# A change to a kernel

A Trainium2 kernel in raw Bass. Each change is traced through the code before it is run; then its result is given, and at the end why.

## The inputs

The reference program's inputs, by name, type and shape:

~~~text
x: float32 [64, 256, 256]
ctx_768: float32 [64, 120, 192]
L0_xattn_Wq: float32 [256, 256]
L0_xattn_Wk: float32 [192, 256]
L0_xattn_Wv: float32 [192, 256]
L0_xattn_Wo: float32 [256, 256]
L0_xattn_bo: float32 [256]
L0_ffn_ln1_g: float32 [256]
L0_ffn_ln1_b: float32 [256]
L0_ffn_w1: float32 [1024, 256]
L0_ffn_b1: float32 [1024]
L0_ffn_ln2_g: float32 [1024]
L0_ffn_ln2_b: float32 [1024]
L0_ffn_w2: float32 [256, 1024]
L0_ffn_b2: float32 [256]
~~~

## The kernel

This version passes the check below. Parts that the changes do not touch are left out, as marked.

~~~python
from contextlib import ExitStack
import numpy as np
import concourse.bass as bass
from concourse import mybir
P = 128
ALU = mybir.AluOpType
ACT = mybir.ActivationFunctionType
AX = mybir.AxisListType
F32 = mybir.dt.float32
F16 = mybir.dt.float16
BF16 = mybir.dt.bfloat16
HEADS = 8
LN_EPS = 1e-5
QMAX = 127.0
CLIP = 1e-5
MAGIC = 12582912.0
HALF_ONE = 1536.0
SUM_SCALE = 1.0 / 64.0
MAGIC_H = MAGIC + float(0x6600)
def live(b, n):
    return not isinstance(b, int) or 0 <= b < n
# ... lines 22 to 24 left out
def steps(eng, first, last, skew_first, skew_last, body, unroll=2, aside={}):
# ... lines 26 to 37 left out
def xattn_ffn(nc, KV, x, x_t, ctx_t_in, wq, wk, wv, wo, bo, ln1_g, ln1_b, w1, b1, ln2_g, ln2_b, w2, b2, out):
    NB, ROWS, D = x.shape
    KP = ctx_t_in.shape[3]
    F = w1.shape[2]
    T = ROWS // P
    C = D // P
    FC = F // P
# ... lines 45 to 52 left out
    with ExitStack() as ctx:
        def sb(name, shape, dt=F32, scope=ctx):
            return scope.enter_context(nc.sbuf_tensor(name, shape, dt))
        def sem(name):
            return ctx.enter_context(nc.semaphore(name))
        banks = ctx.enter_context(nc.psum_tensor("banks", [P, 8, 512], F32))
        bank = [banks[:, n, :] for n in range(4)]
# ... lines 60 to 80 left out
        w2_t = sb("w2_t", [P, FC, D], BF16)
# ... lines 82 to 91 left out
        h_dq = sb("h_dq", [P, NB, T])
# ... lines 93 to 210 left out
        w2_sum = sb("w2_sum", [P, D], BF16)
        neg_one = sb("neg_one", [P, P], F16)
        g_sum = sb("g_sum", [P, 2, T])
        g_nm = sb("g_nm", [P, 2, T])
# ... lines 215 to 218 left out
        g_inv = sb("g_inv", [P, 2, T])
        g_qs = sb("g_qs", [P, 2, T])
# ... lines 221 to 235 left out
        gelu_done = sem("gelu_done")
        gnm_done = sem("gnm_done")
        ssq_done = sem("ssq_done")
        gve_done = sem("gve_done")
        gr_done = sem("gr_done")
        g_centred = sem("g_centred")
        g_affine = sem("g_affine")
        g_maxed = sem("g_maxed")
        floor_set = sem("floor_set")
        g_inverted = sem("g_inverted")
        gqs_done = sem("gqs_done")
        gdq_done = sem("gdq_done")
        gq_done = sem("gq_done")
        gt_ps = sem("gt_ps")
        gt_done = sem("gt_done")
        y2_ps = sem("y2_ps")
        out_done = sem("out_done")
# ... lines 253 to 258 stand in the diff
        last_out = sem("last_out")
        last_stored = sem("last_stored")
        w_abs = sb("w_abs", [P, 2, 2])
        w_inv = sb("w_inv", [P, 2])
        early_mem = ExitStack()
        x_in = sb("x_in", [P, 2, T, D], scope=early_mem)
        xt = sb("xt", [P, 2, C, ROWS], scope=early_mem)
        x_sq = sb("x_sq", [P, 2, T, D], BF16, scope=early_mem)
        x1_sq = sb("x1_sq", [P, 2, T, D], BF16, scope=early_mem)
        r_bc = sb("r_bc", [P, 2, ROWS], scope=early_mem)
        ctx_t = sb("ctx_t", [P, 2, 2, KP], scope=early_mem)
        w1_raw = sb("w1_raw", [P, C, F], scope=early_mem)
        w2_raw = sb("w2_raw", [P, FC, D], scope=early_mem)
        b1_cols = sb("b1_cols", [P, F // P], scope=early_mem)
        b1_part = sb("b1_part", [P, 3, F // P], BF16, scope=early_mem)
        wq_sb = sb("wq_sb", [P, C, D], scope=early_mem)
# ... lines 275 to 277 left out
        g2_bc = sb("g2_bc", [P, F], scope=ffn_mem)
        b2n_bc = sb("b2n_bc", [P, F], scope=ffn_mem)
        bias_st = sb("bias_st", [P, 2, P], BF16, scope=ffn_mem)
        g = sb("g", [P, 2, T, F], scope=ffn_mem)
        gn_low = sb("gn_low", [P, 2, T, F + 4], scope=ffn_mem)
# ... lines 283 to 286 left out
        v_sb = sb("v_sb", [KV, 4, D], scope=late_mem)
        o_raw = sb("o_raw", [P, 2, C, ROWS], scope=late_mem)
        late_mem.close()
        res = sb("res", [P, 4, T, D], scope=ffn_mem)
        g_t = sb("g_t", [P, T, FC, P], F16, scope=ffn_mem)
        g_t_last = sb("g_t_last", [P, T, FC, P], F16, scope=ffn_mem)
        g_dev = sb("g_dev", [P, T, F], BF16, scope=ffn_mem)
        gn_high = sb("gn_high", [P, 2, T, F + 4], scope=ffn_mem)
        gn_rows = [gn_low[:, 0, :, :], gn_low[:, 1, :, :], gn_high[:, 0, :, :], gn_high[:, 1, :, :]]
        gn = [a[:, :, 0:F] for a in gn_rows]
        gn_floor = [a[:, :, F:F + 1] for a in gn_rows]
        gn_floored = [a[:, :, 0:F + 1] for a in gn_rows]
        gn_half = [a.bitcast(F16) for a in gn_rows]
        gt_p = banks[:, 0:T, :].bitcast(F16).rearrange("p t (f n) -> p t f n", n=P)
        gt_words = banks[:, 0:T, :]
        y2_last = [bank[3][:, 0:D], pair_a[:, 0, 0:D]]
        g_t_last_words = g_t_last[:, :, :, :].rearrange("p t f n -> p t (f n)").bitcast(F32)
        g_t_words = g_t[:, :, :, :].rearrange("p t f n -> p t (f n)").bitcast(F32)
        y2_p = bank[2].rearrange("p (t n) -> p t n", t=T)
        y2_tiles = [y2_p[:, t, :] for t in range(T)]
        biast_p = bank[3][:, 512 - P:512]
        u_p = [pair_a.rearrange("p a n -> p (a n)"), pair_b.rearrange("p a n -> p (a n)")]
# ... lines 309 to 315 left out
        with nc.Block() as block:
            @block.sync
            def _(sp):
                def load_rows():
                    for dst, src in ((g1_bc, ln1_g), (b1n_bc, ln1_b), (b2_bc, b2)):
                        sp.dma_start(dst[:, :], src.rearrange("(a n) -> a n", a=1).to_broadcast([P, D])).then_inc(rows_load, 16)
# ... lines 322 to 337 left out
                def load_last():
                    sp.dma_start(wo_sb[:, :, :], wo.rearrange("(c p) n -> p c n", p=P)).then_inc(s_load, 16)
                    sp.dma_start(bo_bc[:, :], bo.rearrange("(a n) -> a n", a=1).to_broadcast([P, D])).then_inc(s_load, 16)
                def load_gains():
                    sp.wait_ge(x_ssq, NB * T)
                    for dst, src in ((g2_bc, ln2_g), (b2n_bc, ln2_b)):
                        sp.wait_ge(kvq_ps, NB)
                        sp.dma_start(dst[:, :], src.rearrange("(a n) -> a n", a=1).to_broadcast([P, F])).then_inc(gains_loaded, 16)
# ... lines 346 to 358 left out
                def attn(i, n):
# ... lines 360 to 374 left out
                    if live(b, NB) and not (isinstance(b, int) and b == 0):
                        after(sp, q_done, b - 1)
                        sp.wait_ge(r_stored[p], i * 8 + 16 + 8 * p)
                        sp.dma_start(r_bc[:, p, :], r_rows[b].rearrange("(a n) -> a n", a=1).to_broadcast([P, ROWS])).then_inc(r_loaded[p], 16)
# ... lines 379 to 403 left out
            def _(pool):
# ... lines 405 to 432 left out
                def round_weight(n):
                    m, raw = weight_part(n)
                    pool.wait_ge(mean_done, 2)
                    pool.tensor_scalar(raw, raw, w_inv[:, m:m + 1], MAGIC, ALU.mult, ALU.add).then_inc(w_rounded, 1)
# ... lines 437 to 442 left out
                def split_scales(m):
# ... lines 444 to 448 left out
                    pool.tensor_copy(bias_row[:, v, :, 0:3], h_inv[:, v, :].unsqueeze(3).to_broadcast([P, n, T, 3])).then_inc(split_chain, 1)
# ... lines 450 to 452 left out
                    pool.tensor_copy(bias_row[:, v, :, 3:5], h_res[:, v, :].unsqueeze(3).to_broadcast([P, n, T, 2])).then_inc(split_chain, 1)
# ... lines 454 to 461 left out
                def add_bo(b, r):
                    pool.wait_ge(xr_loaded[r], (b - r) * 4 + 16)
                    pool.tensor_tensor(xr[:, r, :, :], xr[:, r, :, :], bo_bc[:, :].unsqueeze(1).to_broadcast([P, T, D]),
                                       ALU.add).then_inc(xr_done, 1)
                def add_b2(b, r):
                    pool.wait_ge(h_centred, b + 1)
                    pool.tensor_tensor(xr[:, r, :, :], xr[:, r, :, :], b2_bc[:, :].unsqueeze(1).to_broadcast([P, T, D]),
                                       ALU.add).then_inc(b2_done, 1)
# ... lines 470 to 477 left out
                def scale_rows(b, m):
                    after(pool, h_affine, b - 1)
                    pool.wait_ge(x1_ssq, b * T + T)
                    pool.tensor_tensor(f_ve[:, m, :], f_ssq[:, m, :], var_mul[:, :], ALU.mult).then_inc(f_ve_done, 1)
                    pool.wait_ge(f_ve_done, 2 * b + 1)
                    pool.tensor_tensor(f_ve[:, m, :], f_ve[:, m, :], var_add[:, :], ALU.add).then_inc(f_ve_done, 1)
                    pool.wait_ge(f_ve_done, 2 * b + 2)
                    pool.tensor_tensor(f_r[:, m, :], f_ve[:, m, :], neg_half[:, 0:T], ALU.pow).then_inc(f_r_done, 1)
                def attn(i, n):
# ... lines 487 to 491 left out
                    if live(b, NB):
                        pool.wait_ge(x_ssq, b * T + T)
                        pool.tensor_tensor(x_var[:, q, :], x_dev[:, q, :], inv_d3[:, :], ALU.mult).then_inc(r_chain, 1)
                        pool.wait_ge(r_chain, b * 2 + 1)
                        pool.tensor_tensor(x_ve[:, q, :], x_var[:, q, :], eps_t[:, :], ALU.add).then_inc(r_chain, 1)
# ... lines 497 to 514 left out
                def store(b, r):
                    pool.wait_ge(out_done, b * T + T)
                    pool.dma_start(out[b].rearrange("(t p) n -> p t n", p=P), res[:, r, :, :],
                                   accum_op=ALU.add).then_inc(stored[r], 16)
                def out_scale(b, r):
                    pool.tensor_tensor(g_dq[:, r, :], g_max[:, r, :], w_out[:, 0:1].to_broadcast([P, T]),
                                       ALU.mult).then_inc(gdq_done, 1)
                def quantise_rows(t, r):
                    p = r % 2
                    pool.tensor_scalar(gn[r][:, t, :], gn[r][:, t, :], g_qs[:, p, t:t + 1], MAGIC_H,
                                       ALU.mult, ALU.add).then_inc(gq_done, 1)
                def ffn(j, n):
# ... lines 527 to 529 left out
                    if live(b, NB):
                        if live(j, NB):
                            pool.wait_ge(g_affine, j * T + T)
                        pool.wait_ge(gqs_done, b + 1)
                        if isinstance(j, int) and j == 1:
                            pool.wait_ge(w_out_done, 1)
                        out_scale(b, r3)
# ... lines 537 to 539 left out
                    if live(b, NB):
                        after(pool, g_affine, j * T)
# ... lines 542 to 544 left out
                    if live(b, NB):
                        store(b, r)
# ... lines 547 to 562 left out
                quantise(NB - 2, 2)
                add_b2(NB - 1, 3)
                ffn(2, 2)
                quantise(NB - 1, 3)
                for r in range(4):
# ... lines 568 to 585 stand in the diff
            def _(dve):
                dve.memset(ones[:, :], 1.0).then_inc(s_const, 1)
                dve.memset(neg_one[:, :], -HALF_ONE).then_inc(s_const, 1)
                dve.memset(sum_sel[:, :, :], 0.0).then_inc(s_sel, 1)
                dve.memset(nm_part[:, :, :], 0.0).then_inc(s_sel, 1)
# ... lines 591 to 595 left out
                for c in range(C):
                    dve.scalar_tensor_tensor(out=wq_c[:, c, :], in0=bank[1][:, 0:D], scalar=-1.0 / D, in1=wq_sb[:, c, :],
                                             op0=ALU.mult, op1=ALU.add).then_inc(wq_centred, 1)
                dve.wait_ge(s_id, 2)
                dve.wait_ge(r_done, 1)
                dve.tensor_tensor(r_diag[:, :, :], ident_h[:, :].unsqueeze(2).to_broadcast([P, P, T]),
                                  x_r[:, 0, :].unsqueeze(1).to_broadcast([P, P, T]), ALU.mult).then_inc(r_spread, 1)
                dve.wait_ge(s_map, 5)
                dve.tensor_reduce(head_row[:, :], head_map[:, :, :, :], AX.XY, ALU.add).then_inc(s_head, 1)
                dve.tensor_reduce(part_sign[:, :], part_sel[:, :], AX.X, ALU.add).then_inc(s_head, 1)
                dve.tensor_reduce(block_row[:, :], head_map[:, :, :, :].rearrange("p c j b -> p b c j"), AX.XY, ALU.add).then_inc(s_head, 1)
                dve.wait_ge(s_head, 3)
                dve.tensor_copy(head_sel[:, :, :], head_row[:, :].unsqueeze(2).to_broadcast([P, C, KP])).then_inc(s_head, 1)
# ... lines 609 to 612 left out
                def mean_magnitude():
                    dve.wait_ge(mag_sum, 1)
                    dve.tensor_scalar(w_mean[:, :], bank[1][:, 0:2], 1.0 / (F * D), CLIP, ALU.mult, ALU.max).then_inc(mean_done, 1)
                    dve.wait_ge(mean_done, 1)
                    dve.reciprocal(w_inv[:, :], w_mean[:, :]).then_inc(mean_done, 1)
                    dve.tensor_scalar(w_out[:, :], w_mean[:, 1:2], 1.0 / QMAX, None, ALU.mult).then_inc(w_out_done, 1)
# ... lines 619 to 627 left out
                def invert_scales(n):
                    v = slice(SPLIT[n], SPLIT[n + 1])
                    if n == 2:
                        dve.wait_ge(hq_done, SPLIT[n + 1])
                        dve.tensor_scalar(h_dq[:, v, :], h_dq[:, v, :], w_mean[:, 0:1], None, ALU.mult).then_inc(scale_done, 1)
                    dve.wait_ge(scale_done, n + 1)
                    dve.reciprocal(h_inv[:, v, :], h_dq[:, v, :]).then_inc(scale_inv, 1)
                def split_last():
# ... lines 636 to 638 left out
                    dve.tensor_copy(bias_row[:, v, :, 0:3], h_inv[:, v, :].unsqueeze(3).to_broadcast([P, n, T, 3])).then_inc(last_split, 1)
# ... lines 640 to 642 left out
                    dve.tensor_copy(bias_row[:, v, :, 3:5], h_res[:, v, :].unsqueeze(3).to_broadcast([P, n, T, 2])).then_inc(last_split, 1)
# ... lines 644 to 655 left out
                def smallest(b, turned_maxima):
# ... lines 657 to 660 left out
                    dve.tensor_tensor(nm_t[:, :, :], nm_row[:, :].unsqueeze(1).to_broadcast([P, RB, 32]),
                                      block_sel[:, :].unsqueeze(2).to_broadcast([P, RB, 32]), ALU.mult).then_inc(nmt_done, 1)
                def attn(i, n):
# ... lines 664 to 678 left out
                    if live(b, NB):
                        dve.wait_ge(xr_done, b + 1)
                        dve.wait_ge(y_ps, b + 1)
                        dve.tensor_tensor(xr[:, r2, :, :], y_p, xr[:, r2, :, :], ALU.add).then_inc(x1_done, 1)
                    b = i - 1
                    if live(b, NB):
                        after(dve, spread_ps, b - 1)
                        dve.wait_ge(hi_done, b + 1)
                        dve.scalar_tensor_tensor(out=inv_part[:, q, :], in0=inv_hi[:, q, :], scalar=part_sign[:, 0:1],
                                                 in1=inv_sum[:, q, :], op0=ALU.mult, op1=ALU.add).then_inc(split_done, 1)
                    b = i - 3
                    if live(b, NB):
                        after(dve, hq_cast, b - 3)
                        dve.wait_ge(x1_ssq, b * T + T)
                        for t in range(T):
                            last = dve.scalar_tensor_tensor(out=h[:, r1, t, :], in0=xr[:, r1, t, :],
                                                            scalar=f_mean[:, q, t:t + 1], in1=g1_bc[:, :],
                                                            op0=ALU.subtract, op1=ALU.mult)
# ... lines 697 to 699 left out
                        for t in range(T):
                            last = dve.scalar_tensor_tensor(out=h[:, r1, t, :], in0=h[:, r1, t, :],
                                                            scalar=f_r[:, q, t:t + 1], in1=b1n_bc[:, :],
                                                            op0=ALU.mult, op1=ALU.add)
# ... lines 704 to 709 left out
                        dve.tensor_scalar(h_cl[:, q, :], h_max[:, q, :], CLIP, 1.0 / QMAX,
                                          ALU.max, ALU.mult).then_inc(h_clipped, 1)
# ... lines 712 to 714 left out
                    if live(b, NB):
                        after(dve, raw_ps, b - 1)
                        if isinstance(b, int) and b == 0:
# ... lines 718 to 721 left out
                        dve.tensor_tensor(q_t[:, p, :, :].rearrange("p m (t n) -> p m t n", t=T),
                                          q_p.rearrange("p m (t n) -> p m t n", t=T),
                                          r_bc[:, p, :].rearrange("p (n t) -> p t n", t=T).unsqueeze(1).to_broadcast([P, C, T, P]),
                                          ALU.mult).then_inc(q_done, 1)
                    b = i - 1
                    if live(b, NB):
# ... lines 728 to 730 left out
                        dve.tensor_tensor(o_t[:, q, :, :], spread_p, o_raw[:, q, :, :], ALU.mult).then_inc(on_done, 1)
                def invert_largest(j, n):
                    p = n % 2
                    after(dve, gqs_done, j - 1)
                    dve.wait_ge(g_maxed, j + 1)
                    dve.reciprocal(g_inv[:, p, :], g_max[:, n, :]).then_inc(g_inverted, 1)
                def centre(j, n):
# ... lines 738 to 747 stand in the diff
                def ffn(j, n, centred=False):
                    p = n % 2
                    if not centred:
                        centre(j, n)
                    dve.wait_ge(gr_done, j + 1)
                    for t in range(T):
                        dve.wait_ge(g_centred, j * T + t + 1)
                        dve.scalar_tensor_tensor(out=gn[n][:, t, :], in0=gn[n][:, t, :], scalar=g_r[:, p, t:t + 1],
                                                 in1=b2n_bc[:, :], op0=ALU.mult, op1=ALU.add).then_inc(g_affine, 1)
                    if isinstance(j, int) and j < 4:
                        dve.wait_ge(floor_set, j + 1)
                    after(dve, gdq_done, j - 3)
                    dve.wait_ge(g_affine, j * T + T)
                    dve.tensor_reduce(g_max[:, n, :], gn_floored[n], AX.X, ALU.max,
                                      apply_absolute_value=True).then_inc(g_maxed, 1)
                    if isinstance(j, int) and (j < 4 or j == NB - 1):
                        invert_largest(j, n)
                def add_y(b, r):
                    dve.wait_ge(xr_done, b + 1)
                    dve.wait_ge(y_ps, b + 1)
                    dve.tensor_tensor(xr[:, r, :, :], y_p, xr[:, r, :, :], ALU.add).then_inc(x1_done, 1)
# ... lines 769 to 773 left out
                def split(b, r):
# ... lines 775 to 777 left out
                    dve.scalar_tensor_tensor(out=inv_part[:, p, :], in0=inv_hi[:, p, :], scalar=part_sign[:, 0:1],
                                             in1=inv_sum[:, p, :], op0=ALU.mult, op1=ALU.add).then_inc(split_done, 1)
                def weigh(b, r):
# ... lines 781 to 784 left out
                    dve.tensor_tensor(o_t[:, p, :, :], spread_p, o_raw[:, p, :, :], ALU.mult).then_inc(on_done, 1)
                def statistics(b, r):
# ... lines 787 to 796 left out
                    dve.tensor_scalar(f_ve[:, p, :], f_mv[:, p, :, 1], 1.0 + LN_EPS, LN_EPS * LN_EPS,
                                      ALU.mult, ALU.add).then_inc(last_ve, 1)
                def centre_h(b, r, mean):
                    p = r % 2
                    dve.wait_ge(hq_cast, b - 3)
                    for t in range(T):
                        last = dve.scalar_tensor_tensor(out=h[:, r, t, :], in0=xr[:, r, t, :],
                                                        scalar=mean[t], in1=g1_bc[:, :],
                                                        op0=ALU.subtract, op1=ALU.mult)
                    last.then_inc(h_centred, 1)
                def affine_h(b, r):
# ... lines 808 to 810 left out
                    for t in range(T):
                        last = dve.scalar_tensor_tensor(out=h[:, r, t, :], in0=h[:, r, t, :],
                                                        scalar=f_r[:, p, t:t + 1], in1=b1n_bc[:, :],
                                                        op0=ALU.mult, op1=ALU.add)
# ... lines 815 to 820 left out
                    dve.tensor_scalar(h_cl[:, p, :], h_max[:, p, :], CLIP, 1.0 / QMAX,
                                      ALU.max, ALU.mult).then_inc(h_clipped, 1)
# ... lines 823 to 841 left out
                statistics(NB - 1, 3)
                centre_h(NB - 1, 3, [f_mv[:, 1, t, 0:1] for t in range(T)])
                ffn(2, 2)
                affine_h(NB - 1, 3)
                ffn(3, 3)
# ... lines 847 to 852 stand in the diff
                    dve.wait_ge(g_centred, (NB - 1) * T + t + 1)
                    dve.scalar_tensor_tensor(out=gn[3][:, t, :], in0=gn[3][:, t, :], scalar=g_r[:, 1, t:t + 1],
                                             in1=b2n_bc[:, :], op0=ALU.mult, op1=ALU.add).then_inc(g_affine, 1)
                dve.wait_ge(gdq_done, NB - 4)
                dve.wait_ge(gqs_done, NB - 2)
                dve.wait_ge(gq_done, (NB - 2) * T)
                for t in range(T):
                    dve.wait_ge(g_affine, (NB - 1) * T + t + 1)
                    dve.tensor_reduce(g_max[:, 3, t:t + 1], gn_floored[3][:, t, :], AX.X, ALU.max,
                                      apply_absolute_value=True).then_inc(last_max, 1)
                    dve.wait_ge(last_max, t + 1)
                    dve.reciprocal(g_inv[:, 1, t:t + 1], g_max[:, 3, t:t + 1]).then_inc(last_inv, 1)
# ... lines 865 to 871 stand in the diff
                dve.wait_ge(b2_done, NB)
                dve.wait_ge(stored[2], (NB - 4) * 4)
                dve.wait_ge(y2_ps, NB - 1)
                dve.wait_ge(gdq_done, NB)
                for t in range(T):
                    add_residual(NB - 2, t, 2, y2_tiles)
                dve.wait_ge(stored[3], (NB - 4) * 4)
                for t in range(T):
                    dve.wait_ge(last_y, t + 1)
                    add_residual(NB - 1, t, 3, y2_last)
            @block.scalar
            def _(act):
# ... lines 884 to 888 left out
                def place_weight(n):
                    m, part = n // 2, n % 2
                    raw, wt = ((w1_raw, w1_t), (w2_raw, w2_t))[m]
                    cols = slice(part * C * F // 2, (part + 1) * C * F // 2)
                    act.wait_ge(w_clamped, n + 1)
                    act.activation(wt[:, :, :].rearrange("p a n -> p (a n)")[:, cols],
                                   raw[:, :, :].rearrange("p a n -> p (a n)")[:, cols], ACT.Copy, bias=-MAGIC).then_inc(tern_done, 1)
                def magnitude(n):
                    m, part = n // 2, n % 2
                    raw, wt = ((w1_raw, w1_t), (w2_raw, w2_t))[m]
                    cols = slice(part * C * F // 2, (part + 1) * C * F // 2)
# ... lines 900 to 904 left out
                def scale_rows(n):
# ... lines 906 to 908 left out
                    act.activation(h_dq[:, v, :], h_dq[:, v, :], ACT.Copy, scale=w_mean[:, 0:1]).then_inc(scale_done, 1)
                aside[NB - 8] = lambda: scale_rows(0)
                aside[NB - 7] = lambda: scale_rows(1)
                def cast_rows(b, r):
                    act.wait_ge(hq_done, b + 1)
                    after(act, turned[r], (b - r) * 4)
                    act.activation(hq[:, r, :, :], h[:, r, :, :], ACT.Copy, bias=-MAGIC).then_inc(hq_cast, 1)
# ... lines 916 to 926 left out
                def copy_o(b, p):
                    after(act, on_done, b - 1)
                    act.wait_ge(o_ps, b + 1)
                    act.activation(o_raw[:, p, :, :], o_p, ACT.Copy).then_inc(o_done, 1)
                def high_half(b, p):
                    after(act, split_done, b - 1)
                    act.wait_ge(inv_done, b + 1)
                    act.activation(inv_hi[:, p, :], inv_sum[:, p, :], ACT.Copy).then_inc(hi_done, 1)
                def exponentials(b, p, banks_):
                    after(act, sum_ps, b - 1)
                    act.wait_ge(sc_ps, b + 1)
                    for j in banks_:
                        act.activation(probs[:, p, j, :, :], sc_p[0:KV, j, :, :], ACT.Exp, scale=SCALE).then_inc(probs_done, 1)
                def copy_keys_values(b, p, r):
# ... lines 941 to 943 left out
                    act.activation(k_t[:, p, :, :], k_p, ACT.Copy).then_inc(k_done, 1)
                    after(act, o_ps, b - 3)
                    act.activation(v_sb[:, r, :], v_p, ACT.Copy).then_inc(v_done, 1)
                def copy_first_scales():
                    act.wait_ge(r_spread_ps, 1)
                    act.activation(r_bc[:, 0, :], r_first_p, ACT.Copy).then_inc(r_first, 1)
                aside[-3] = copy_first_scales
                def attn(i, n):
# ... lines 952 to 954 left out
                    if isinstance(i, int) and i == 0:
# ... lines 956 to 961 left out
                    if live(b, NB):
                        after(act, r_chain, 2 * b - 3)
                        act.wait_ge(x_loaded[p], (b - p) * 8 + 16)
                        for t in range(T):
                            act.activation(x_sq[:, p, t, :], x_in[:, p, t, :], ACT.Copy,
                                           accum_out=x_sum[:, p, t:t + 1]).then_inc(x_summed, 1)
                        for t in range(T):
                            act.wait_ge(x_summed, b * T + t + 1)
                            act.activation(x_sq[:, p, t, :], x_in[:, p, t, :], ACT.Square, scale=-float(D),
                                           bias=x_sum[:, p, t:t + 1], accum_out=x_dev[:, p, t:t + 1]).then_inc(x_ssq, 1)
                    if isinstance(i, int) and i == NB - 1:
                        bias_turned(0, 0)
                    if live(i - 1, NB):
                        high_half(i - 1, q)
                    if live(i, NB) and not (isinstance(i, int) and i == 0):
# ... lines 977 to 989 stand in the diff
                    act.activation(g_nm[:, p, :], g_sum[:, p, :], ACT.Copy, scale=-1.0 / F).then_inc(gnm_done, 1)
                def deviations(b, p):
                    deviation(b, 0, p)
                    mean(b, p)
                    second_deviation(b, p)
                def second_deviation(b, p):
                    deviation(b, 1, p)
                    after(act, gr_done, b - 1)
                    act.wait_ge(ssq_done, b * T + T)
                    act.activation(g_ve[:, p, :], g_ssq[:, p, :], ACT.Copy, scale=1.0 / F ** 3, bias=LN_EPS).then_inc(gve_done, 1)
                def bias_turned(b, p):
                    act.wait_ge(bt_ps, b + 2)
                    after(act, u_ps, (b - 2) * T)
                    act.activation(bias_st[:, p, :], biast_p, ACT.Copy).then_inc(bt_done, 2)
                def quant_scale(b, r):
                    p = r % 2
                    after(act, gq_done, (b - 1) * T)
                    act.wait_ge(g_inverted, b + 1)
                    act.activation(g_qs[:, p, :], g_inv[:, p, :], ACT.Copy, scale=QMAX).then_inc(gqs_done, 1)
                def gelus_turned(b):
                    for t in range(T):
                        act.wait_ge(gt_ps, b * T + t + 1)
                        after(act, y2_ps, b)
                        act.activation(g_t_words[:, t, :], gt_words[:, t, :], ACT.Copy).then_inc(gt_done, 1)
                def residual(b, t, r):
                    act.wait_ge(y2_ps, b + 1)
                    act.wait_ge(gdq_done, b + 1)
                    if t == 0:
                        after(act, stored[r], (b - r) * 4)
                    act.activation(res[:, r, t, :], y2_p[:, t, :], ACT.Copy, scale=g_dq[:, r, t:t + 1]).then_inc(out_done, 1)
                def ffn(j, n):
                    q = 1 - n % 2
                    b = j + 1
                    if live(b, NB):
                        after(act, g_centred, j * T)
                        for t in range(T):
# ... lines 1026 to 1032 stand in the diff
                        for t in range(T):
                            residual(b, t, (n + 1) % 4)
                    b = j + 3
                    if n % 2 == 1 and live(b, NB):
                        bias_turned(b, n // 2)
                    b = j - 2
                    if live(b, NB):
                        gelus_turned(b)
                def copy_weight_sum():
                    act.wait_ge(w2s_ps, 1)
                    act.activation(w2_sum[:, :], w2s_p, ACT.Copy).then_inc(w2_summed, 1)
                aside[NB - 2] = copy_weight_sum
                steps(act, A0, NB, L0, L1, attn, 4, aside)
                act.activation(table[:, :], ones[:, 0:1], ACT.Gelu)
# ... lines 1047 to 1057 left out
                act.wait_ge(g_centred, T)
# ... lines 1059 to 1061 left out
                cast_rows(NB - 3, 1)
                quant_scale(0, 0)
                bias_turned(4, 0)
                ffn(2, 2)
                cast_rows(NB - 2, 2)
# ... lines 1067 to 1078 stand in the diff
                def strip(j):
                    return slice(32 * j, 32 * j + 32)
                pe.wait_ge(s_const, N_CONST)
                pe.wait_ge(wq_load, 16)
                for c in range(C):
                    last = pe.matmul(bank[1][:, 0:D], ones[:, :], wq_sb[:, c, :], start=(c == 0), stop=(c == C - 1))
# ... lines 1085 to 1099 left out
                def sum_weights():
# ... lines 1101 to 1104 left out
                    for f in range(FC):
                        last = pe.matmul(w2s_p, ident_b[:, :], w2_t[:, f, :], start=(f == 0), stop=(f == FC - 1))
                    last.then_inc(w2s_ps, 1)
                aside = {-2: row_maps, 0: last_loads, W_STEP + 12: sum_magnitudes}
                def rows_up(b, n):
                    pe.wait_ge(bt_done, b + 2 - n % 2)
                    if isinstance(b, int) and b < 6:
                        pe.wait_ge(turned[n], 16 * (b // 4) + 16)
                    for t in range(T):
                        after(pe, gelu_done, (b - 1) * T + t + 1)
                        for m in range(F // 512):
                            cols = slice(m * 512, (m + 1) * 512)
                            for c in range(C):
                                pe.matmul(u_p[t][:, cols], h_t[:, b, t * C + c, :], w1_t[:, c, cols],
                                          start=(c == 0), stop=False, skip_group_check=True)
                    for m in range(F // 512):
                        for t in range(T):
                            k = 32 * (T * (n % 2) + t)
                            cols = slice(m * 512, (m + 1) * 512)
                            last = pe.matmul(u_p[t][:, cols], bias_st[k:k + NBIAS, n // 2, :],
                                             bias_mov[k:k + NBIAS, cols], start=False, stop=True, skip_group_check=True)
                    last.then_inc(u_ps, T)
                def first_rows_up(t):
                    for m in range(F // 512):
                        cols = slice(m * 512, (m + 1) * 512)
                        for c in range(C):
                            pe.matmul(u_p[t][:, cols], h_t[:, 0, t * C + c, :], w1_t[:, c, cols],
                                      start=(c == 0), stop=False, skip_group_check=True)
                    for m in range(F // 512):
                        cols = slice(m * 512, (m + 1) * 512)
                        last = pe.matmul(u_p[t][:, cols], bias_st[32 * t:32 * t + NBIAS, 0, :],
                                         bias_mov[32 * t:32 * t + NBIAS, cols], start=False, stop=True, skip_group_check=True)
                    last.then_inc(u_ps, 1)
                def turn_bias(b):
                    after(pe, bt_done, b)
                    pe.matmul(biast_p, bias_row[:, bass.ds(b, 2), :, :].rearrange("p b t n -> p (b t n)"), ident_b[:, :],
                              start=True, stop=True).then_inc(bt_ps, 2)
                def turn_gelus(b, t, r):
                    after(pe, gt_done, (b - 1) * T + t + 1)
# ... lines 1144 to 1154 stand in the diff
                    if n % 2 == 1 and live(b, NB):
                        turn_bias(b)
                    b = j - 2
                    if live(b, NB):
                        if isinstance(b, int) and b == 0:
                            pe.wait_ge(on_done, NB)
                        for t in range(T):
                            pe.wait_ge(gq_done, b * T + t + 1)
                            if isinstance(b, int) and b == 0 and t == 1:
                                pe.wait_ge(x1_done, NB)
                            turn_gelus(b, t, r2)
# ... lines 1166 to 1169 left out
                    if live(b, NB):
                        after(pe, out_done, b * T)
                        if isinstance(b, int) and b == 0:
                            pe.wait_ge(x1_done, NB)
                            pe.wait_ge(w2_summed, 1)
                        for t in range(T):
                            rows_down(b, t, y2_tiles, g_t, t == 0)
                        pe.matmul(y2_p, neg_one[:, :], w2_sum[:, :].unsqueeze(1).to_broadcast([P, T, D]),
                                  start=False, stop=True, skip_group_check=True).then_inc(y2_ps, 1)
                def scores(b, p):
# ... lines 1180 to 1182 left out
                    for c in range(C):
                        for j in range(HC):
                            last = pe.matmul(sc_p[:, j, c, :], k_t[strip(j), p, c, :], q_t[strip(j), p, c, :],
                                             start=(c == 0), stop=False, skip_group_check=True)
# ... lines 1187 to 1221 left out
                def sums(b, p):
                    after(pe, on_done, b)
                    for c in range(C):
                        for t in range(T):
                            for j in range(HC):
                                last = pe.matmul(sum_p[strip(j), :], sum_sel[0:KV, c * T + t, :],
                                                 probs[:, p, j, c, t * P:(t + 1) * P],
                                                 start=(c == 0 and t == 0), stop=(c == C - 1 and t == T - 1),
                                                 skip_group_check=True)
# ... lines 1231 to 1274 left out
                def attn(i, n):
# ... lines 1276 to 1295 left out
                    if live(i, NB) and not (isinstance(i, int) and i == 0):
                        shift(i)
                    if live(i + 2, NB):
                        keys(i + 2, p)
                        if isinstance(i, int) and i == -2:
                            spread_first_scales()
                        if isinstance(i, int) and i == -1:
                            turn_first_minima()
                        queries(i + 2, p)
                    if isinstance(i, int) and i == -1:
                        shift(0)
                    if isinstance(i, int) and i == NB - 2:
                        sum_weights()
                    if isinstance(i, int) and i == NB - 1:
# ... lines 1310 to 1327 left out
                project(NB - 1, 1)
                ffn(1, 1)
                ffn(2, 2)
                ffn(3, 3)
                for r in range(4):
# ... lines 1333 to 1355 stand in the diff
def laid_out(inputs):
    a = {name: np.asarray(v) for name, v in inputs.items()}
    nb, rows, d = a["x"].shape
    a["x_t"] = a["x"].transpose(0, 2, 1).reshape(nb, d // P, P, rows).transpose(0, 2, 1, 3)
    turned = a["ctx_768"].transpose(0, 2, 1)
# ... lines 1361 to 1363 left out
    for name, w in (("w1_t", a["L0_ffn_w1"]), ("w2_t", a["L0_ffn_w2"])):
# ... lines 1365 to 1381 left out
~~~

## The check

Each version is built for the chip and then run in the instruction-level simulator with its race detector on. The run must end, and the outputs must be finite and agree with the reference within bounds. A version can fail by a data race, a semaphore race, a deadlock, NaN or inf, wrong values, a read of memory that it has not written, or a refusal by the build. The simulator fills memory that was never written with NaN and refuses most reads of bytes that still belong to an earlier tile.

## Change 1, to the kernel above

~~~diff
--- before.py
+++ after.py
@@ -253,6 +253,7 @@
         stored = [sem(f"stored{r}") for r in range(4)]
         last_max = sem("last_max")
         last_inv = sem("last_inv")
+        prev_qs = sem("prev_qs")
         last_qs = sem("last_qs")
         last_quant = sem("last_quant")
         last_y = sem("last_y")
@@ -568,18 +569,20 @@
                     pool.wait_ge(x1_stored[r], NB * 4)
                 ffn(3, 3)
                 steps(pool, 4, NB - 1, FFN_L0, FFN_L1, ffn, 4)
-                pool.wait_ge(g_affine, NB * T)
-                pool.wait_ge(gqs_done, NB - 1)
-                out_scale(NB - 2, 2)
+                pool.wait_ge(prev_qs, 1)
                 for t in range(T):
                     quantise_rows(t, 2)
+                out_scale(NB - 2, 2)
+                store(NB - 5, 3)
+                store(NB - 4, 0)
+                store(NB - 3, 1)
                 pool.wait_ge(last_qs, 1)
                 quantise_rows(0, 3)
-                store(NB - 5, 3)
+                pool.wait_ge(last_qs, 2)
+                pool.tensor_scalar(gn[3][:, 1, F // 2:F], gn[3][:, 1, F // 2:F], g_qs[:, 1, 1:2], MAGIC_H,
+                                   ALU.mult, ALU.add).then_inc(last_quant, 1)
                 pool.wait_ge(last_max, T)
                 out_scale(NB - 1, 3)
-                store(NB - 4, 0)
-                store(NB - 3, 1)
                 for r in range(4):
                     pool.wait_ge(stored[r], NB * 4 if r < 2 else NB * 4 - 16)
             @block.vector
@@ -738,10 +741,13 @@
                     p = n % 2
                     dve.wait_ge(gnm_done, j + 1)
                     after(dve, gt_ps, (j - 3) * T)
+                    last = isinstance(j, int) and j == NB - 1
+                    if last:
+                        dve.wait_ge(ssq_done, NB * T)
                     for t in range(T):
-                        dve.scalar_tensor_tensor(out=gn[n][:, t, :], in0=g[:, p, t, :], scalar=g_nm[:, p, t:t + 1],
+                        dve.scalar_tensor_tensor(out=gn[n][:, t, :], in0=u_p[t] if last else g[:, p, t, :], scalar=g_nm[:, p, t:t + 1],
                                                  in1=g2_bc[:, :], op0=ALU.add, op1=ALU.mult).then_inc(g_centred, 1)
-                        if t == 0 and not (isinstance(j, int) and j < 5):
+                        if t == 0 and not last and not (isinstance(j, int) and j < 5):
                             invert_largest(j - 1, (n + 3) % 4)
                     if isinstance(j, int) and j < 4:
                         dve.memset(gn_floor[n], CLIP).then_inc(floor_set, 1)
@@ -847,6 +853,10 @@
                 invert_scales(2)
                 split_last()
                 steps(dve, 4, NB - 1, FFN_L0, FFN_L1, ffn, 4)
+                invert_largest(NB - 2, 2)
+                dve.wait_ge(g_inverted, NB - 1)
+                dve.wait_ge(gq_done, (NB - 3) * T)
+                dve.tensor_scalar(g_qs[:, 0, :], g_inv[:, 0, :], QMAX, None, ALU.mult).then_inc(prev_qs, 1)
                 centre(NB - 1, 3)
                 dve.wait_ge(gr_done, NB)
                 for t in range(T):
@@ -865,7 +875,7 @@
                     dve.wait_ge(last_inv, t + 1)
                     dve.tensor_scalar(g_qs[:, 1, t:t + 1], g_inv[:, 1, t:t + 1], QMAX, None, ALU.mult).then_inc(last_qs, 1)
                 dve.wait_ge(last_qs, T)
-                dve.tensor_scalar(gn[3][:, 1, :], gn[3][:, 1, :], g_qs[:, 1, 1:2], MAGIC_H, ALU.mult, ALU.add).then_inc(last_quant, 1)
+                dve.tensor_scalar(gn[3][:, 1, 0:F // 2], gn[3][:, 1, 0:F // 2], g_qs[:, 1, 1:2], MAGIC_H, ALU.mult, ALU.add).then_inc(last_quant, 1)
                 def add_residual(b, t, r, y):
                     dve.scalar_tensor_tensor(out=res[:, r, t, :], in0=y[t], scalar=g_dq[:, r, t:t + 1],
                                              in1=xr[:, r, t, :], op0=ALU.mult, op1=ALU.add).then_inc(last_out, 1)
@@ -977,13 +987,15 @@
                         exponentials(i, p, range(HC))
                     if live(i - 2, NB):
                         row_statistics(i - 2, p, (n + 2) % 4)
+                def gelus(b, t, p):
+                    return u_p[t] if isinstance(b, int) and b == NB - 1 else g[:, p, t, :]
                 def deviation(b, t, p):
                     act.wait_ge(gelu_done, b * T + t + 1)
-                    act.activation(g_dev[:, t, :], g[:, p, t, :], ACT.Square, scale=-float(F),
+                    act.activation(g_dev[:, t, :], gelus(b, t, p), ACT.Square, scale=-float(F),
                                    bias=g_sum[:, p, t:t + 1], accum_out=g_ssq[:, p, t:t + 1]).then_inc(ssq_done, 1)
                 def gelu(b, t, p):
                     act.wait_ge(u_ps, b * T + t + 1)
-                    act.activation(g[:, p, t, :], u_p[t], ACT.Gelu, scale=h_dq[:, b, t:t + 1],
+                    act.activation(gelus(b, t, p), u_p[t], ACT.Gelu, scale=h_dq[:, b, t:t + 1],
                                    accum_out=g_sum[:, p, t:t + 1]).then_inc(gelu_done, 1)
                 def mean(b, p):
                     act.wait_ge(gelu_done, b * T + T)
@@ -1026,7 +1038,7 @@
                             gelu(b, t, q)
                         deviations(b, q)
                     b = j - 1
-                    if live(b, NB):
+                    if live(b, NB - 2):
                         quant_scale(b, (n + 3) % 4)
                     b = j - 3
                     if live(b, NB):
@@ -1067,12 +1079,15 @@
                 ffn(3, 3)
                 cast_rows(NB - 1, 3)
                 steps(act, 4, NB, FFN_L0, FFN_L1, ffn, 4)
-                for t in range(T):
-                    residual(NB - 3, t, 1)
-                gelus_turned(NB - 2)
-                for t in range(T):
-                    act.wait_ge(gt_ps, (NB - 1) * T + t + 1)
-                    act.activation(g_t_last_words[:, t, :], gt_words[:, t, :], ACT.Copy).then_inc(gt_done, 1)
+                for b, words in ((NB - 2, g_t_last_words), (NB - 1, g_t_words)):
+                    for t in range(T):
+                        act.wait_ge(gt_ps, b * T + t + 1)
+                        if b == NB - 1 and t == 0:
+                            act.wait_ge(y2_ps, NB - 2)
+                        act.activation(words[:, t, :], gt_words[:, t, :], ACT.Copy).then_inc(gt_done, 1)
+                    if b == NB - 2:
+                        for t in range(T):
+                            residual(NB - 3, t, 1)
             @block.tensor
             def _(pe):
                 low, high = slice(0, HALF), slice(HALF, P)
@@ -1144,11 +1159,12 @@
                     for f in range(FC):
                         last = pe.transpose(gt_p[:, t, f, :], gn_half[r][:, t, 2 * f * P:2 * (f + 1) * P:2], ident_h[:, :])
                     last.then_inc(gt_ps, 1)
-                def rows_down(b, t, y, turned_rows, first):
+                def rows_down(b, t, y, turned_rows, first, final=False):
                     pe.wait_ge(gt_done, b * T + t + 1)
                     for f in range(FC):
-                        pe.matmul(y[t], turned_rows[:, t, f, :], w2_t[:, f, :],
-                                  start=(first and f == 0), stop=False, skip_group_check=True)
+                        last = pe.matmul(y[t], turned_rows[:, t, f, :], w2_t[:, f, :], start=(first and f == 0),
+                                         stop=(final and f == FC - 1), skip_group_check=True)
+                    return last
                 def ffn(j, n):
                     r2 = (n + 2) % 4
                     b = j + 3
@@ -1333,23 +1349,25 @@
                     pe.wait_ge(turned[r], NB * 4)
                 pe.wait_ge(last_split, 5)
                 steps(pe, 4, NB, FFN_L0, FFN_L1, ffn, 4)
-                pe.wait_ge(gq_done, (NB - 2) * T + 1)
-                turn_gelus(NB - 2, 0, 2)
+                for t in range(T):
+                    pe.wait_ge(gq_done, (NB - 2) * T + t + 1)
+                    turn_gelus(NB - 2, t, 2)
                 pe.wait_ge(out_done, (NB - 2) * T)
-                rows_down(NB - 2, 0, y2_tiles, g_t, True)
-                pe.wait_ge(gq_done, (NB - 2) * T + 2)
-                turn_gelus(NB - 2, 1, 2)
+                pe.matmul(y2_p, neg_one[:, :], w2_sum[:, :].unsqueeze(1).to_broadcast([P, T, D]),
+                          start=True, stop=False, skip_group_check=True)
+                for t in range(T):
+                    last = rows_down(NB - 2, t, y2_tiles, g_t_last, False, True)
+                last.then_inc(y2_ps, 1)
+                pe.wait_ge(g_centred, NB * T)
+                pe.wait_ge(ssq_done, NB * T)
+                for t in range(T):
+                    pe.matmul(y2_last[t], neg_one[:, :], w2_sum[:, :], start=True, stop=False, skip_group_check=True)
                 pe.wait_ge(gq_done, (NB - 1) * T + 1)
                 turn_gelus(NB - 1, 0, 3)
-                rows_down(NB - 2, 1, y2_tiles, g_t, False)
-                pe.matmul(y2_p, neg_one[:, :], w2_sum[:, :].unsqueeze(1).to_broadcast([P, T, D]),
-                          start=False, stop=True, skip_group_check=True).then_inc(y2_ps, 1)
-                rows_down(NB - 1, 0, y2_last, g_t_last, True)
-                pe.matmul(y2_last[0], neg_one[:, :], w2_sum[:, :], start=False, stop=True, skip_group_check=True).then_inc(last_y, 1)
-                pe.wait_ge(last_quant, 1)
+                pe.wait_ge(last_quant, 2)
                 turn_gelus(NB - 1, 1, 3)
-                rows_down(NB - 1, 1, y2_last, g_t_last, True)
-                pe.matmul(y2_last[1], neg_one[:, :], w2_sum[:, :], start=False, stop=True, skip_group_check=True).then_inc(last_y, 1)
+                for t in range(T):
+                    rows_down(NB - 1, t, y2_last, g_t, False, True).then_inc(last_y, 1)
 INS = ["x", "x_t", "ctx_t", "L0_xattn_Wq", "L0_xattn_Wk", "L0_xattn_Wv", "L0_xattn_Wo", "L0_xattn_bo",
        "L0_ffn_ln1_g", "L0_ffn_ln1_b", "w1_t", "L0_ffn_b1", "L0_ffn_ln2_g", "L0_ffn_ln2_b",
        "w2_t", "L0_ffn_b2"]
~~~

### Trace

1. Hunks in order.
 - A new semaphore `prev_qs`.
 - Pool tail: `prev_qs` replaces the `g_affine` and `gqs_done` waits. The three stores move up, and Pool quantises the upper half of `gn[3]` t=1.
 - `centre`: for j = NB-1, in0 becomes PSUM `u_p[t]`, a `ssq_done` wait is added and the inner inversion is dropped.
 - DVE tail: an early inversion for NB-2, then `g_qs[:, 0]` written by DVE.
 - DVE quantises only the lower half of `gn[3]` t=1.
 - ACT: `gelus` puts the last batch's gelu in `u_p[t]`; `quant_scale` stops at NB-3.
 - ACT tail: `g_t_last` serves NB-2 and `g_t` serves NB-1, with `residual(NB-3)` between them.
 - PE: `rows_down` gains `final`, and the tail is reordered with the `neg_one` matmuls first.

2. Are the tests `b == NB - 1` and `j == NB - 1` reached with integers? `live(b, NB)` accepts any non-integer. `bias_turned(j+3)` must already be refused at j = NB-3, an odd slot, since the tail fixes NB-2 at slot 2. So the last steps are peeled, and ACT's j = NB-2 (gelu NB-1) and j = NB-1 are integers. DVE calls `centre(NB - 1, 3)` explicitly.

3. In-place gelu: `act.activation(gelus(b, t, p), u_p[t], ACT.Gelu, ...)` reads and writes the same fp32 PSUM words. The Trainium skill's PSUM page lets ScalarE write 4-byte dtypes there. Input and output coincide exactly, in one instruction. `wait_ge(u_ps, b*T+t+1)` puts it after PE's matmuls, and one increment by T covers both pairs. `deviation` reads the result after `gelu_done`. No batch NB exists to overwrite `u_p`.

4. Could DVE's read of `u_p` meet ACT on the same bank? ACT's accesses for NB-1 are gelu 0 and 1, then deviation 0 and 1. DVE waits `ssq_done` ≥ NB*T, so both deviations have completed. ACT then touches only banks 0 and 1 (`gt_words`) and bank 2 (`y2_p`), while `pair_a` and `pair_b` are used apart from these. The operands are one PSUM tensor and SBUF `g2_bc`, which is within the limit of one PSUM input. The mean is ready through `gnm_done` ≥ NB. No collision.

5. Inversion count. For j < 4 inversion is in `ffn`; `centre(5)` inverts 4, and so on, and `centre(NB-2)` inverts NB-3, giving `g_inverted` = NB-2. `invert_largest(NB-2, 2)` makes it NB-1, and `dve.wait_ge(g_inverted, NB - 1)` is met by exactly that. Its own wait, `g_maxed` ≥ NB-1, comes from `ffn(NB-2)`. With `last` excluded there is no double inversion.

6. `g_qs[:, 0, :]` moves from ACT to DVE. Its previous reader is Pool's quantisation of NB-4, complete at `gq_done` = (NB-3)*T, which is the wait given. ACT's write for NB-4 precedes that quantisation. ACT's final `gqs_done` is NB-2. Which waits want more? Pool's NB-1 wait is removed; DVE keeps NB-2; Pool's loop at j = NB-2 serves NB-3, since the tail serves NB-2, and so asks NB-2. All are satisfiable.

7. Pool tail without `g_affine` ≥ NB*T. `prev_qs` follows the maximum and the affine of NB-2, so `gn[2]` is written and DVE has finished reading it. `out_scale(NB-2, 2)` overwrites `g_dq[:, 2]`, last read by `residual(NB-6)`. The tail begins its stores at NB-5, so the loop has already run `store(NB-6)`, which waits `out_done` ≥ (NB-5)*T. `out_scale(NB-1, 3)` is likewise behind `store(NB-5)`.

8. Do the earlier stores block Pool in a cycle? `store(NB-3)` needs `out_done` = (NB-2)*T, from `residual(NB-3)`. ACT reaches that after copying both NB-2 transposes, which need `gq_done` = (NB-1)*T, and Pool issued those two quantisations before the stores. The residual also needs `y2_ps` = NB-2, from PE's loop, and `gdq_done` = NB-2, from Pool's loop. PE turns both NB-2 tiles before it waits `out_done`. Nothing in this chain needs `last_qs`, so there is no cycle.

9. Last batch quantisation. `quantise_rows(0, 3)` waits `last_qs` 1, after DVE's reduction of t=0; DVE goes on with t=1, other bytes. For t=1, `last_qs` 2 follows that row's reduction. Pool writes F//2:F and DVE 0:F//2, which are disjoint. Could PE's `wait_ge(last_quant, 2)` be met by the wrong increments? There are only two, one from each engine, so 2 requires both. `gq_done` ends at (NB-1)*T+1, which is PE's wait for t=0.

10. ACT buffers. `g_t_last` takes NB-2 first. `g_t` for NB-1 overwrites what `rows_down(NB-3)` read; `act.wait_ge(y2_ps, NB - 2)` closes that. Increments of `gt_done` stay in batch and tile order. PE reads `g_t_last` for NB-2 and `g_t` for NB-1, matching the writers. Each transpose waits `gt_done` ≥ (b-1)*T+t+1 before refilling bank t.

11. PE accumulation. For NB-2, `neg_one` with `start=True` writes all 512 columns of bank 2 after `out_done` = (NB-2)*T, so its former contents have been read. Both `rows_down` calls then run with first False and add onto set bits; `last.then_inc(y2_ps, 1)` sits on t=1's final matmul, and matmuls complete in program order. For NB-1, `y2_last[0]` is in bank 3 and `y2_last[1]` in `pair_a`, separate banks, so one start does not clear the other's bits. Reordering integer sums such as 1536·Σw leaves them below 2^24, so the value is unchanged.

12. Is `pair_a` free at the preload? Its readers are ACT's deviation and DVE's `centre`. PE waits `g_centred` ≥ NB*T and `ssq_done` ≥ NB*T. Bank 3's last turned bias was read before `bt_done`, which `rows_up` waits on.

13. DVE's end: `y2_ps` ≥ NB-1 matches one increment per batch, and `last_y` ≥ t+1 one increment per tile. `gdq_done` ≥ NB comes from Pool after `last_max`, before any DVE wait on it. PE's g_centred wait depends on `centre(NB-1)`, whose inputs (`gq_done` (NB-3)*T, `gr_done` NB, `ssq_done`) come from the loops. No cycle.

14. Weighing: no fault was found. The riskiest new access is PE's preload into `pair_a`, which still holds the last gelus; `pe.wait_ge(g_centred, NB * T)` with `pe.wait_ge(ssq_done, NB * T)` closes it. What remains is the left-out body of `steps` and of Pool's `ffn`. The forecast is a pass.

Verdict before the run: it passes the check (chance of passing: 88 in 100).

### Result

The version passed the check. It also gave the right result on a Trainium2 chip.

## Why change 1 passed

A near version failed with a data race:

~~~text
PsumBankConflict: PSUM bank conflict (core 0): DVE READ(banks) and the earlier Activation READ(banks) both use PSUM bank 6, partitions 0-31, and nothing orders them: the earlier instruction is Activation instruction #1812 and engine DVE is only synchronized with Activation instructions through #1811.
Prior Instruction I-6381 : ACT Activation wait:S[gelu_done]>=128 out=[dt.bfloat16@g_dev_set+1024:[[2048, 128], [1, 1024]], dt.float32@g_ssq_set+3:[[4, 128], [1, 1]]] in=[dt.float32@banks_set+3072:[[4096, 128], [1, 1024]], dt.float32@g_sum_set+3:[[4, 128], [1, 1]], -1024, 0] func=ActivationFunctionType.Square  update:S[ssq_done]++1
[cut]
~~~

From that version to this one:

~~~diff
--- before.py
+++ after.py
@@ -743,4 +743,6 @@
                     after(dve, gt_ps, (j - 3) * T)
                     last = isinstance(j, int) and j == NB - 1
+                    if last:
+                        dve.wait_ge(ssq_done, NB * T)
                     for t in range(T):
                         dve.scalar_tensor_tensor(out=gn[n][:, t, :], in0=u_p[t] if last else g[:, p, t, :], scalar=g_nm[:, p, t:t + 1],
~~~

The riskiest change is that the last gelus stay in PSUM: ACT's `deviation` and DVE's `centre` now both read `u_p[t]`. The wait already there, `dve.wait_ge(gnm_done, j + 1)`, is too weak. `deviations` runs `deviation(b, 0, p)`, `mean(b, p)`, then `second_deviation(b, p)`, so `gnm_done` rises before the second Square runs. `dve.wait_ge(ssq_done, NB * T)` closes this, because it counts both Squares.

The near version lacks only that wait. Its message names the ACT Square with `wait:S[gelu_done]>=128` and output `g_ssq_set+3`, which is `deviation` for t=1, p=1. Its input `banks_set+3072` starts at bank 6 (3072/512). DVE was ordered only through ACT #1811, likely `mean`, while the Square is #1812. The DVE side, likely the t=1 read of `u_p[1]`, is not printed.

Two reads suffice: the deciding rule is in the message and in the Trainium skill's PSUM page, which says reads of one bank and quadrant by two engines collide, ScalarE with VectorE included. Earlier batches were protected because `centre` read `g` in SBUF. The passing version's chip result was right; no chip result is given for the near version.

The trace in hindsight. The forecast was right. Step 4 decided it: it asked whether DVE could meet ACT on a bank of `u_p` and closed it with the `ssq_done` wait, the line the near version lacks. It did not mention that `gnm_done` is signalled between the two Squares, which is why the older wait is insufficient. One detail of step 13 is false but harmless: `centre(NB - 1, 3)` does not wait on `gr_done`, since `dve.wait_ge(gr_done, NB)` stands after that call, so PE's `g_centred` wait does not depend on it. Step 14 ranked PE's preload into `pair_a` as the riskiest access, while the near version's fault lay in the read of step 4. Step 2's peeling of the last iterations and step 7's loop stores rested on the left-out bodies of `steps` and Pool's `ffn`; the pass settles these doubts for the checked run. The recounts agree: `g_inverted` reaches NB-1, `gqs_done` from ACT ends at NB-2, `gq_done` ends at (NB-1)*T+1.

To carry over. When an operand moves from SBUF to PSUM, check that each reader on another engine waits for the last access to that bank, reads included; a semaphore raised between two of those accesses is not enough.
